# A change to a kernel

A Trainium2 kernel in raw Bass. Each change is traced through the code before it is run; then its result is given, and at the end why.

## The inputs

The reference program's inputs, by name, type and shape:

~~~text
x: float32 [16, 128, 128]
ctx_1024: float32 [16, 128, 128]
L0_attn_gamma1: float32 [128]
L0_attn_beta1: float32 [128]
L0_attn_wq: float32 [128, 16, 8]
L0_attn_wk: float32 [128, 16, 8]
L0_attn_wv: float32 [128, 16, 8]
L0_attn_wo: float32 [16, 8, 128]
L0_attn_w1: float32 [128, 512]
L0_attn_b1: float32 [512]
L0_attn_w2: float32 [512, 128]
L0_attn_b2: float32 [128]
L0_xattn_q_w: float32 [128, 128]
L0_xattn_q_b: float32 [128]
L0_xattn_kv_w: float32 [256, 128]
L0_xattn_kv_b: float32 [256]
L0_xattn_qn_w: float32 [8]
L0_xattn_qn_b: float32 [8]
L0_xattn_kn_w: float32 [8]
L0_xattn_kn_b: float32 [8]
L0_xattn_out_w: float32 [128, 128]
L0_xattn_out_b: float32 [128]
L0_ffn_W1: float32 [8, 128, 512]
L0_ffn_b1: float32 [8, 512]
L0_ffn_W2: float32 [8, 512, 128]
L0_ffn_b2: float32 [8, 128]
~~~

## The kernel

This version passes the check below. Parts that the changes do not touch are left out, as marked.

~~~python
from contextlib import ExitStack
import numpy as np
import concourse.bass as bass
from concourse import mybir
F32 = mybir.dt.float32
BF16 = mybir.dt.bfloat16
I32 = mybir.dt.int32
U32 = mybir.dt.uint32
ALU = mybir.AluOpType
ACT = mybir.ActivationFunctionType
AX = mybir.AxisListType
P = 128
B = 16
H = 16
HD = 8
GB = 4
G = B // GB
W = GB * P
NTOK = B * P
NF = 4
NE = 8
SLOTS = B + NE - 1
AHEAD = 2
EARLY = 4
REGION = P + NTOK
ROW = P + 4
STAB = 0.001
LN_EXP = "natural_log_exp_and_others"
# ... lines 29 to 38 left out
CONSTS = ("ident", "center", "mean8", "same_head", "rotate", "cos", "sin", "lower", "ones", "row0")
SMALL = 416
def constants():
# ... lines 42 to 48 left out
    scale = HD ** -0.5
# ... lines 50 to 72 left out
def decoder_layer(nc, x, ctx_in, attn_w, w1, w2, col_params, row_params, xw, eW1, eb1, eW2, eb2, consts, ones_row,
# ... lines 74 to 76 left out
    out_rows = out.rearrange("b s e -> (b s) e")
    with ExitStack() as ctx:
        def sb(name, shape, dt=F32):
            return ctx.enter_context(nc.sbuf_tensor(name, shape, dt))
        def sem(name):
            return ctx.enter_context(nc.semaphore(name))
        X = sb("X", [P, NTOK])
        N = sb("N", [P, NTOK])
        LNT = sb("LNT", [P, NTOK])
        QP = sb("QP", [P, NTOK])
        KP = sb("KP", [P, NTOK])
        V = sb("V", [P, NTOK])
        ADD = sb("ADD", [P, NTOK])
        CTX = sb("CTX", [P, NTOK])
        KVS = sb("KVS", [P, B, P + H])
        PART = sb("PART", [P, 2, 3, W], BF16)
# ... lines 93 to 112 left out
        XS = kpk_f[:, 0:(SLOTS + 1) * ROW].rearrange("p (s r) -> p s r", r=ROW)
        XST = qpk_f[:, 0:(SLOTS + 1) * P]
        HE = kpk_f[:, (SLOTS + 1) * ROW:(SLOTS + 1) * ROW + 2 * NF * P].rearrange("p (c t) -> p c t", c=2 * NF)
        XE = PART[:, :, :, :].rearrange("p a n w -> p (a n w)").bitcast(F32)[:, 0:EARLY * ROW].rearrange("p (s r) -> p s r", r=ROW)
        XET = qpk_f[:, (SLOTS + 1) * P:(SLOTS + 1) * P + EARLY * P]
        early_at = (SLOTS + 1) * ROW + 2 * NF * P
        HEE = [kpk_f[:, early_at + n * 2 * NF * P:early_at + (n + 1) * 2 * NF * P].rearrange("p (c t) -> p c t", c=2 * NF) for n in range(2)]
        RESE, OUTNE, XBSE = (qpk_f[:, 4096 + n * EARLY * P:4096 + (n + 1) * EARLY * P].rearrange("p (s e) -> p s e", e=P) for n in range(3))
        C = sb("C", [P, len(CONSTS) * P + SMALL])
# ... lines 122 to 127 left out
        slot_no = C[:, len(CONSTS) * P + 192:len(CONSTS) * P + 192 + SLOTS + 1]
        slot_end = C[:, len(CONSTS) * P + 224:len(CONSTS) * P + 224 + SLOTS + 1]
# ... lines 130 to 146 left out
        EB2P = LNT[:, 0:NE * P].rearrange("p (e d) -> p e d", e=NE)
# ... lines 148 to 155 left out
        rti = sb("rti", [P, 2, B], I32)
# ... lines 157 to 165 left out
        first = sb("first", [P, NE + 1])
        later = V[:, 3 * W:3 * W + (SLOTS + 1) * (NE - 1)].rearrange("p (t e) -> p t e", e=NE - 1)
        skipped = V[:, W:W + 2 * (SLOTS + 1) * (NE - 1)].rearrange("p (a t e) -> p a t e", a=2, e=NE - 1)
        skip = sb("skip", [P, 2, NE - 1])
        free = sb("free", [P, NE])
        slot_at = sb("slot_at", [P, 3, SLOTS + 1])
        cnti = sb("cnti", [P, NE + 1], I32)
        rowi = sb("rowi", [P, SLOTS + 1], I32)
        fill = XW[:, :, :].rearrange("p n e -> p (n e)")[:, 0:ROW]
        XC = ADD[:, 4 * P:5 * P]
# ... lines 176 to 186 stand in the diff
        slot_from = sb("slot_from", [P, SLOTS + 1])
        class_step = sb("class_step", [P, NE - 1])
        estE = sb("estE", [P, EARLY, 6])
        emvE = sb("emvE", [P, EARLY, 4])
        tokE = sb("tokE", [P, EARLY], U32)
        est = sb("est", [P, 6])
        emv = sb("emv", [P, 4])
        tok_next = sb("tok_next", [P, 1], U32)
        tok_u = sb("tok_u", [P, 1], U32)
        ps = ctx.enter_context(nc.psum_tensor("ps", [P, 8, W], F32))
# ... lines 197 to 267 left out
        s_rt = sem("s_rt"); s_rt_pool = sem("s_rt_pool")
        s_oh = sem("s_oh"); s_rank = sem("s_rank")
        s_ranked = sem("s_ranked"); s_pos = sem("s_pos"); s_cnt = sem("s_cnt")
        s_fillm = sem("s_fillm"); s_sort = sem("s_sort"); s_pad = sem("s_pad"); s_rows = sem("s_rows"); s_xs = [sem(f"s_xs{n}") for n in range(AHEAD + 1)]; s_landed = sem("s_landed"); s_xc = sem("s_xc")
        s_xsT = sem("s_xsT"); s_xst = sem("s_xst")
        s_sort_early = sem("s_sort_early"); s_early = sem("s_early"); s_xe = sem("s_xe");
        s_hE = sem("s_hE"); s_haE = sem("s_haE"); s_yE = sem("s_yE"); s_xbE = sem("s_xbE")
        s_emvE = sem("s_emvE"); s_outE = sem("s_outE")
        s_eb2 = sem("s_eb2")
        s_h = sem("s_h"); s_ha = sem("s_ha"); s_hb = sem("s_hb"); s_ye = sem("s_ye")
        s_xb = sem("s_xb"); s_res = sem("s_res"); s_est = sem("s_est"); s_emv = sem("s_emv")
        s_elv = sem("s_elv"); s_ers = sem("s_ers"); s_outn = sem("s_outn")
        s_next = sem("s_next"); s_out = sem("s_out")
        def registers(values, engine, low, high):
# ... lines 282 to 288 stand in the diff
            xv = x.rearrange("b s e -> s b e")
            for g in range(G):
                sp.dma_start(rows_of(X, g), xv[:, g * GB:(g + 1) * GB, :]).then_inc(ld_x[g], 16)
                if g == 0:
                    sp.dma_start(C[:, 0:2 * P], consts[:, 0:2 * P]).then_inc(ld_mats, 16)
            sp.dma_start(cols[:, 0:12], col_params).then_inc(ld_small, 16)
            sp.dma_start(CTX[:, :].rearrange("p (b e) -> p b e", b=B), ctx_in.rearrange("b s e -> s b e")).then_inc(ld_ctx, 16)
            sp.dma_start(WA[:, :, :], attn_w.rearrange("n e f -> e n f")).then_inc(ld_attn, 16)
            sp.dma_start(XW[:, :, :], xw.rearrange("n o i -> o n i")).then_inc(ld_xw, 16)
            sp.dma_start(C[:, 2 * P:], consts[:, 2 * P:]).then_inc(ld_const, 16)
            sp.dma_start(rows[:, :, :], row_params[None, :, :].to_broadcast([P, 3, P])).then_inc(ld_rows, 16)
            sp.dma_start(W1[:, :], w1).then_inc(ld_ffn, 16)
            sp.dma_start(W2[:, :, :], w2.rearrange("(c p) e -> p c e", p=P)).then_inc(ld_ffn, 16)
            for r in (KROWS, HALF + KROWS):
                sp.dma_start(KPK[r:r + 1, :, :], ones_row).then_inc(ld_ones, 16)
            def write_parts(t, g):
                for n in range(3):
                    sp.wait_ge((s_hi, s_mid, s_lo)[n][t], g + 1)
                    for m in [m for m, part in enumerate((TERMS_K, TERMS_Q)[t]) if part == n]:
                        sp.dma_start(packed_scr[t][:, :, m, :, cs(g)].rearrange("r d i s -> (r d) i s"), PART[:, g % 2, n, :]).then_inc(s_scr[t][g % 2], 16)
            def read_packed(t, g):
                sp.wait_ge(s_scr[t][g % 2], 16 * len(TERMS_K) * (g // 2 + 1))
                if t == 1 and g == 1:
                    sp.wait_ge(s_f2, 3)
                for r in range(2):
                    sp.dma_start((KPK, QPK)[t][HALF * r:HALF * r + KROWS, :, cs(g)],
                                 packed_scr[t][r].rearrange("d m i s -> (d m) i s")[:, :, cs(g)]).then_inc(s_pack[t][g], 16)
            sp.wait_ge(s_fillm, 2)
            sp.dma_start(sorted_scr.rearrange("(h r) c -> r h c", r=REGION)[0:P], fill[:, None, :].to_broadcast([P, NE, ROW])).then_inc(s_pad, 16)
# ... lines 318 to 322 left out
            sp.wait_ge(s_n8[0], G)
            sp.wait_ge(s_kc, G)
            sp.wait_ge(s_v2, G)
            sp.dma_start(EB1[:, :, :], eb1).then_inc(ld_exp, 16)
            sp.dma_start(EW1[:, :, :], eW1.rearrange("e d f -> d e f")).then_inc(ld_exp, 16)
# ... lines 328 to 330 left out
            sp.wait_ge(s_f2, G)
            eW2_rows = eW2.rearrange("e (c p) d -> p e c d", p=P)
            sp.dma_start(EW2[:, 0:NE // 2, :, :], eW2_rows[:, 0:NE // 2]).then_inc(ld_exp, 16)
            sp.wait_ge(s_early, 1)
            early = registers(early_rowi[0:1, :], mybir.EngineType.SP, 0, NTOK)
            sp.wait_ge(s_pad, 16)
            sp.wait_ge(s_sort_early, 16 * 2 * GB)
            for n in range(EARLY):
# ... lines 339 to 355 stand in the diff
            for n in range(SLOTS + 1 - AHEAD, SLOTS + 1):
                relay(n)
        @block.tensor
        def _(pe):
            mm = nc.tensor.matmul
            def transposes(bank, src, g, done, k=GB):
                for j in range(k):
                    last = nc.tensor.transpose(ps[:, bank, j * P:(j + 1) * P], blk(src, g * GB + j), K["ident"])
                last.then_inc(done, 1)
            def keep_clock(n, bank=7):
                for _ in range(n):
# ... lines 367 to 649 left out
            def project(g):
                pe.wait_ge(s_oTs, g + 1)
                pe.wait_ge(s_on, min(GB * (g + 1) + 1, B))
                for j in range(GB):
                    last = mm(ps[:, 4, j * P:(j + 1) * P], blk(QP, g * GB + j), XWT[:, 3, :], start=True, stop=True)
                last.then_inc(s_pr, 1)
# ... lines 656 to 680 left out
            for u in range(4 * B):
# ... lines 682 to 698 left out
                if r == 2 and b > GB and b % GB == 2:
                    project(b // GB - 1)
# ... lines 701 to 716 left out
            def early_transposes():
                pe.wait_ge(s_xe, 16 * EARLY)
                for n in range(EARLY):
                    last = nc.tensor.transpose(ps[:, 5, n * P:(n + 1) * P], XE[:, n, 0:P], K["ident"])
                last.then_inc(s_oT, 1)
            def early_up(n):
                for c in range(2 * NF):
                    if n >= 1 and c % 2 == 0:
                        pe.wait_ge(s_haE, NF * (n - 1) + c // 2 + 1)
                    last = mm(ps[:, c // 2, (c % 2) * P:(c % 2 + 1) * P], EW1[:, c // NF, (c % NF) * P:(c % NF + 1) * P],
# ... lines 727 to 744 stand in the diff
            early_up(0)
            early_up(1)
            early_down(0)
            pe.wait_ge(s_ranked, G - 1)
            ranks(G - 1)
# ... lines 750 to 759 stand in the diff
            for h in range(NE):
                if h == NE // 2 - 1:
                    pe.wait_ge(ld_exp2, 16)
                with pe.Fori(reg[h], reg[h + 1]) as t:
                    pe.wait_ge(s_xst, t + 1)
                    for c in range(2 * NF):
                        e = (h + c // NF) % NE
                        last = mm(ps[:, c // 2, (c % 2) * P:(c % 2 + 1) * P], EW1[:, e, (c % NF) * P:(c % NF + 1) * P],
                                  XST[:, bass.ds(t * P, P)], start=True, stop=True)
# ... lines 769 to 772 left out
                    pe.wait_ge(s_res, t + 1)
# ... lines 774 to 778 left out
                    last.then_inc(s_ye, 1)
        @block.scalar
        def _(act):
            A = nc.scalar.activation
            def inv_std(n, g, eps):
                act.wait_ge(s_mv, G * n + g + 1)
                b = slice(g * GB, (g + 1) * GB)
                A(lnv[:, n, b], mv[:, n, b, 1], ACT.Ln, bias=eps).then_inc(s_lnv, 1)
                act.wait_ge(s_lnv, G * n + g + 1)
                A(rstd[:, n, b], lnv[:, n, b], ACT.Exp, scale=-0.5).then_inc(s_rstd, 1)
            nc.scalar.preload_act_table_set(LN_EXP)
            for g in range(G):
                inv_std(0, g, 1e-6)
            def affine_T(n, g):
                act.wait_ge(s_nT, G * n + g + 1)
                A(LNT[:, cs(g)], ps[:, g % 2, :], ACT.Identity, bias=BETA, scale=GAMMA).then_inc(s_lnT[n], 1)
            def square(t, g, done_mm, bias):
                act.wait_ge(done_mm, g + 1)
                if t == 1:
                    A(V[:, cs(g)], ps[:, head_bank(t, g), :], ACT.Identity, bias=bias)
                A(SQ[t][:, cs(g)], ps[:, head_bank(t, g), :], ACT.Square, bias=bias).then_inc(s_sq[t], 1)
            def head_inv_std(t, g):
                act.wait_ge(s_var[t], g + 1)
                A(RS[t][:, cs(g)], ps[:, var_bank(t, g), :], ACT.Ln, bias=1e-6).then_inc(s_lv[t], 1)
                act.wait_ge(s_lv[t], g + 1)
                A(RS[t][:, cs(g)], RS[t][:, cs(g)], ACT.Exp, scale=-0.5).then_inc(s_rs[t], 1)
            def high_part(t, g):
# ... lines 806 to 810 left out
                nc.scalar.copy(PART[:, g % 2, 0, :], (KN, ADD)[t][:, cs(g)]).then_inc(s_hi[t], 1)
# ... lines 812 to 856 left out
            def gelu_rows(g):
                act.wait_ge(s_f2, g + 1)
                A(LNT[:, cs(g)], ps[:, 2 + g % 2, :], ACT.Gelu, bias=B2C).then_inc(s_g2, 1)
            for g in range(G + 1):
# ... lines 861 to 867 left out
                if g < G:
                    for c in range(NF):
# ... lines 870 to 872 left out
                        A(HT[g % 2][:, c, :], ps[:, 4 + c, :], ACT.Gelu, bias=B1C[:, c:c + 1]).then_inc(s_g1, 1)
# ... lines 874 to 883 left out
                if g == G:
                    nc.scalar.preload_act_table_set(LN_EXP)
# ... lines 886 to 891 left out
            nc.scalar.preload_act_table_set(LN_EXP)
            def negate_max(b):
# ... lines 894 to 896 left out
                A(NEGM[:, b % RING, :], ps[0:H, 7, 0:P], ACT.Copy, scale=-1.0).then_inc(s_negm, 1)
# ... lines 898 to 921 left out
            def inv_std_x2(g):
                act.wait_ge(s_y2, g + 1)
                b = slice(g * GB, (g + 1) * GB)
                A(lnv[:, 3, b], mv[:, 3, b, 1], ACT.Ln, bias=1e-5).then_inc(s_elv, 1)
                act.wait_ge(s_elv, g + 1)
                A(rstd[:, 3, b], lnv[:, 3, b], ACT.Exp, scale=-0.5).then_inc(s_ers, 1)
            for u in range(4 * B):
# ... lines 929 to 932 left out
                A(EXPS[:, u % 4, :], ps[:, 2 + u % 2, :], ACT.Exp).then_inc(s_exp, 1)
# ... lines 934 to 942 left out
                    negate_max(b + 2)
                if r == 2 and b >= 1:
                    copy_results(b - 1)
                if r == 3 and b > GB and b % GB == 1:
                    copy_oT(b // GB - 1)
                if r == 1 and b >= 2 * GB and b % GB == 0:
                    inv_std_x2(b // GB - 2)
# ... lines 950 to 955 stand in the diff
                    act.wait_ge(s_yE, n - 1)
                for k in range(NF):
                    act.wait_ge(s_hE, NF * n + k + 1)
# ... lines 959 to 984 stand in the diff
                    for k in range(2):
                        act.wait_ge(s_h, t * 4 + k + 1)
                        for c in (2 * k, 2 * k + 1):
# ... lines 988 to 997 stand in the diff
            n_st = [0]
            def mean_var(src, n, g, done):
                for j in range(GB):
                    b = g * GB + j
                    nc.vector.bn_stats(st[:, b, :], src(b)).then_inc(s_st, 1)
                    n_st[0] += 1
                for j in range(GB):
                    b = g * GB + j
                    dve.wait_ge(s_st, n_st[0] - GB + 1 + j)
                    last = nc.vector.bn_aggr(mv[:, n, b, :], st[:, b, :])
                last.then_inc(done, 1)
            def normalise(dst, src, n, g, ready, done):
                dve.wait_ge(ready, G * (n % 3) + g + 1)
                for j in range(GB):
                    b = g * GB + j
                    last = ts(dst(b), src(b), mv[:, n, b, 0:1], rstd[:, n, b:b + 1], ALU.subtract, ALU.mult)
                last.then_inc(done, 1)
            for g in range(G + 1):
                if g < G:
                    dve.wait_ge(ld_x[g], 16)
                    mean_var(lambda b: blk(X, b), 0, g, s_mv)
                if g >= 1:
                    normalise(lambda b: blk(N, b), lambda b: blk(X, b), 0, g - 1, s_rstd, s_norm)
            for g in range(G):
                dve.wait_ge(s_q, g + 1)
                ts(QP[:, cs(g)], ps[:, 2 + g % 2, :], 0.0, STAB, ALU.max, ALU.add).then_inc(s_qp, 1)
                dve.wait_ge(s_kv, g + 1)
                ts(KP[:, cs(g)].rearrange("p (n j e) -> p n j e", n=2, j=2), kv_rows(g)[:, :, :, 0, :], 0.0, STAB, ALU.max, ALU.add).then_inc(s_kp, 1)
            def head_norm(t, g, bias):
                dve.wait_ge(s_rs[t], g + 1)
                if t == 0:
                    stt(out=KN[:, cs(g)], in0=ps[:, head_bank(t, g), :], scalar=bias, in1=KS[:, cs(g)],
                        op0=ALU.add, op1=ALU.mult).then_inc(s_n8[t], 1)
                else:
                    tt(V[:, cs(g)], V[:, cs(g)], KP[:, cs(g)], ALU.mult).then_inc(s_n8[t], 1)
# ... lines 1033 to 1046 left out
            for g in range(G):
# ... lines 1048 to 1051 left out
                tt(o[:, :, :, 0:P], kvs_rows(g)[:, :, :, 0:P], K["same_head"][:, None, None, :].to_broadcast([P, 2, 2, P]), ALU.mult)
                tt(o[:, :, :, P:P + H], kvs_rows(g)[:, :, :, P:P + 1].to_broadcast([P, 2, 2, H]),
                   head_mask[:, None, None, :].to_broadcast([P, 2, 2, H]), ALU.mult).then_inc(s_kvsm, 1)
            head_norm(0, 0, KBC)
            for g in range(G):
# ... lines 1057 to 1063 left out
                for j in range(GB):
# ... lines 1065 to 1067 left out
                    last = tt(blk(KP, b).rearrange("p (h d) -> p h d", d=HD), o.rearrange("p (h d) -> p h d", d=HD),
                              RD[:, b, :][:, :, None].to_broadcast([P, H, HD]), ALU.mult)
                last.then_inc(s_att, 1)
            head_norm(0, 1, KBC)
            for g in range(G):
# ... lines 1073 to 1075 left out
                tt(ADD[:, cs(g)], ps[:, 2 + g % 2, :], X[:, cs(g)], ALU.add).then_inc(s_add, 1)
# ... lines 1077 to 1083 left out
            def first_sum(g):
                dve.wait_ge(s_yT, g + 1)
                dve.wait_ge(s_2x, g + 1)
                tt(LNT[:, cs(g)], ps[:, 2 + g % 2, :], X[:, cs(g)], ALU.add).then_inc(s_y, 1)
# ... lines 1088 to 1091 left out
            def times_sin(g):
                dve.wait_ge(s_rot, g + 1)
                tt(QP[:, cs(g)].rearrange("p (b s) -> p b s", b=GB), bank_rows(rot_bank(g)),
                   K["sin"][:, None, :].to_broadcast([P, GB, P]), ALU.mult).then_inc(s_t2, 1)
            def add_rotation(g):
# ... lines 1097 to 1100 left out
                tt(ADD[:, cs(g)], ADD[:, cs(g)], QP[:, cs(g)], ALU.add).then_inc(s_qh, 1)
# ... lines 1102 to 1112 left out
            def maxima(u):
# ... lines 1114 to 1119 left out
                nc.vector.tensor_reduce(M[:, b % RING, c:c + 4], bank_rows(u % 2), AX.X, ALU.max).then_inc(s_max, 1)
            def attention_rows(b):
# ... lines 1122 to 1125 left out
                tt(blk(KP, b).rearrange("p (j f a d) -> p f j a d", j=4, f=2, a=2), o[:, :, :, :, 0:HD],
                   RD[:, b, :].rearrange("p (f j a) -> p f j a", f=2, j=4)[:, :, :, :, None].to_broadcast([P, 2, 4, 2, HD]), ALU.mult).then_inc(s_on, 1)
            def add_x1(g):
                dve.wait_ge(s_pr, g + 1)
                dve.wait_ge(s_x1b, g + 1)
                tt(N[:, cs(g)], ps[:, 4, :], X[:, cs(g)], ALU.add).then_inc(s_y, 1)
                dve.wait_ge(s_y, G + g + 1)
            def row_stats(g, j):
                b = g * GB + j
                nc.vector.bn_stats(st[:, b, :], blk(N, b)).then_inc(s_st, 1)
                n_st[0] += 1
                if j == GB - 1:
                    dve.wait_ge(s_st, n_st[0])
                    for b in range(g * GB, (g + 1) * GB):
                        last = nc.vector.bn_aggr(mv[:, 3, b, :], st[:, b, :])
                    last.then_inc(s_y2, 1)
            def normalise_x2(g):
                normalise(lambda b: X2[:, b, 0:P], lambda b: blk(N, b), 3, g, s_ers, s_x2v)
            steps = [0]
            def step(ins):
                steps[0] += 1
                ins.then_inc(s_rt, 1)
                dve.wait_ge(s_rt, steps[0])
            def experts(g):
                bs = slice(g * GB, (g + 1) * GB)
                SUM, WHOLE = (rt[:, n, bs] for n in range(2))
                dve.wait_ge(s_ers, g + 1)
                step(tt(two[:, :, :], rows_of(N, g)[:, :, 0:2], mv[:, 3, bs, 0:1].to_broadcast([P, GB, 2]), ALU.subtract))
                step(tt(two[:, :, :], two[:, :, :], rstd[:, 3, bs][:, :, None].to_broadcast([P, GB, 2]), ALU.mult))
                step(tt(SUM, two[:, :, 0], two[:, :, 1], ALU.add))
                step(tt(above[:, :, :], SUM[:, :, None].to_broadcast([P, GB, 2 * BOUND]),
                        whole_at[:, None, :].to_broadcast([P, GB, 2 * BOUND]), ALU.is_ge))
                step(nc.vector.tensor_reduce(WHOLE, above[:, :, :], AX.X, ALU.add))
                step(tt(above[:, :, :].rearrange("p b (e m) -> p b e m", e=NE),
                        WHOLE[:, :, None, None].to_broadcast([P, GB, NE, 2 * BOUND // NE]),
                        same_expert[:, None, :, :].to_broadcast([P, GB, NE, 2 * BOUND // NE]), ALU.is_equal))
                step(nc.vector.tensor_reduce(OH[:, bs, :], above[:, :, :].rearrange("p b (e m) -> p b e m", e=NE), AX.X, ALU.add))
            def count_experts(g):
                dve.wait_ge(s_oh, g)
                for b in range(g * GB, (g + 1) * GB - 1):
                    step(tt(CUM[:, b + 1, :], CUM[:, b, :], OH[:, b, :], ALU.add))
# ... lines 1167 to 1169 left out
            def place(g):
                bs = slice(g * GB, (g + 1) * GB)
                HH = rt[:, 6, bs]
                dve.wait_ge(s_rank, g + 1)
                if g >= 1:
                    dve.wait_ge(s_pos, g)
                tt(rank[:, :, :], ps[:, 7, 0:GB * NE].rearrange("p (b e) -> p b e", e=NE), OH[:, bs, :],
                   ALU.mult).then_inc(s_ranked, 1)
                dve.wait_ge(s_ranked, g + 1)
                step(nc.vector.tensor_reduce(HH, rank[:, :, :], AX.X, ALU.add))
                nc.vector.tensor_copy(posu[:, bs], HH).then_inc(s_pos, 1)
            def early_table():
                nc.vector.memset(early_rows[:, :], 0.0)
                step(ts(early_end[:, :], ps[:, 7, (GB + 1) * NE:(GB + 1) * NE + 1], -float(P), None, ALU.add))
                step(ts(early_row[:, :], slot_end[:, 0:EARLY], early_end[:, 0:1], None, ALU.min))
                nc.vector.tensor_copy(early_rowi[:, :], early_row[:, :]).then_inc(s_early, 1)
                step(ts(early_whole[:, :], slot_end[:, 0:EARLY], early_end[:, 0:1], None, ALU.is_le))
# ... lines 1187 to 1195 left out
            for u in range(4 * B):
# ... lines 1197 to 1209 left out
                if u == 4 * (3 * GB + 3):
                    mean_var(lambda b: blk(N, b), 3, 2, s_y2)
                if u == 4 * 3 * GB:
                    place(0)
                if u == 4 * (3 * GB + 1) + 1:
                    experts(1)
                    count_experts(1)
                    normalise_x2(1)
# ... lines 1218 to 1231 stand in the diff
            place(G - 1)
            step(nc.vector.tensor_copy(free[:, :], ps[:, 7, GB * NE:(GB + 1) * NE]))
            step(ts(early_late[:, :], slot_end[:, 1:EARLY + 1], float(P), free[:, 0:1], ALU.add, ALU.is_le))
            step(tt(early_late[:, :], early_late[:, :], early_whole[:, :], ALU.mult))
# ... lines 1236 to 1242 stand in the diff
            tt(skip[:, 1, :], free[:, 1:NE], free[:, 0:NE - 1], ALU.subtract)
            step(nc.vector.tensor_reduce(cnt[:, 0, :], more[:, :, :], AX.X, ALU.add))
            nc.vector.memset(first[:, :], 0.0)
            step(ts(cnt[:, 0, :], cnt[:, 0, :], 1.0, None, ALU.add))
            stt(out=skip[:, 0, :], in0=cnt[:, 0, 0:NE - 1], scalar=-float(P), in1=class_step[:, :], op0=ALU.mult, op1=ALU.add)
# ... lines 1248 to 1312 stand in the diff
            nc.gpsimd.memset(V1[:, :, P:P + 1], 1.0).then_inc(s_v1, 1)
            nc.gpsimd.memset(VA[0][:, :], 0.0).then_inc(s_va1, 1)
            nc.gpsimd.memset(VA[1], 0.0).then_inc(s_va1, 1)
            pool.wait_ge(s_va1, 2)
            for n in range(2):
                for a in range(2):
                    c = 2 * a * (HD + 1) + HD
                    nc.gpsimd.memset(VAUG[n][:, :, :, c:c + 1], 1.0).then_inc(s_va1, 1)
# ... lines 1321 to 1323 left out
            def low(t, g, src, rest):
                pool.wait_ge(s_hi[t], g + 1)
                tt(rest[:, cs(g)], src[:, cs(g)], PART[:, g % 2, 0, :], ALU.subtract).then_inc(s_r1[t], 1)
                pool.wait_ge(s_mid[t], g + 1)
                tt(PART[:, g % 2, 2, :], rest[:, cs(g)], PART[:, g % 2, 1, :], ALU.subtract).then_inc(s_lo[t], 1)
            def key_parts(g):
                pool.wait_ge(s_n8[0], g + 1)
                ts(KN[:, cs(g)], KN[:, cs(g)], KNW, KNB, ALU.mult, ALU.add).then_inc(s_aff[0], 1)
# ... lines 1332 to 1334 left out
            for g in range(G):
                pool.wait_ge(s_add, g + 1)
                tt(X[:, cs(g)], X[:, cs(g)], ADD[:, cs(g)], ALU.add).then_inc(s_2x, 1)
            key_parts(2)
            key_parts(3)
            def x1_plus_bias(g):
                pool.wait_ge(s_norm, G * 2 + g + 1)
                tt(rows_of(X, g), rows_of(N, g), rows[:, 2, :][:, None, :].to_broadcast([P, GB, P]), ALU.add).then_inc(s_x1b, 1)
            def query_affine(g):
                pool.wait_ge(s_n8[1], g + 1)
                ts(V[:, cs(g)], V[:, cs(g)], QNW, QNB, ALU.mult, ALU.add).then_inc(s_aff[1], 1)
                pool.wait_ge(s_aff[1], g + 1)
                tt(rows_of(ADD, g), rows_of(V, g), K["cos"][:, None, :].to_broadcast([P, GB, P]), ALU.mult).then_inc(s_t1, 1)
# ... lines 1348 to 1350 left out
            low(1, 0, ADD, KP)
            query_affine(1)
            low(1, 1, ADD, KP)
            query_affine(2)
            query_affine(3)
            low(1, 2, ADD, KP)
            low(1, 3, ADD, KP)
# ... lines 1358 to 1362 left out
            nc.gpsimd.tensor_copy(X2[:, :, P:ROW], token_no[:, :, None].to_broadcast([P, B, ROW - P]))
            pool.wait_ge(s_qc, G)
            pool.dma_start(EB2, eb2[None, :, :].to_broadcast([P, NE, P])).then_inc(s_out, 16)
            pool.wait_ge(s_out, 16)
            tt(EB2P[:, 0:NE - 1, :], EB2[:, 0:NE - 1, :], EB2[:, 1:NE, :], ALU.add)
            tt(EB2P[:, NE - 1, :], EB2[:, NE - 1, :], EB2[:, 0, :], ALU.add).then_inc(s_eb2, 1)
            pool.wait_ge(s_eb2, 1)
            ts(EB2P[:, :, :], EB2P[:, :, :], 0.5, 1.0, ALU.mult, ALU.mult).then_inc(s_eb2, 1)
# ... lines 1371 to 1375 left out
            def normalise_rows(g):
                pool.wait_ge(s_ers, g + 1)
                for j in range(GB):
                    b = g * GB + j
                    last = ts(X2[:, b, 0:P], blk(N, b), mv[:, 3, b, 0:1], rstd[:, 3, b:b + 1], ALU.subtract, ALU.mult)
                last.then_inc(s_x2, 1)
            def route_first():
# ... lines 1383 to 1388 left out
                pool_step(ts(SIGN, SUM, 0.0, 2.0, ALU.is_ge, ALU.mult))
                pool_step(ts(SIGN, SIGN, -1.0, 1.0, ALU.add, ALU.mult))
                pool_step(tt(MAG, SUM, SIGN, ALU.mult))
                pool_step(nc.gpsimd.tensor_copy(whole, MAG))
                pool_step(nc.gpsimd.tensor_copy(NEAR, whole))
                pool_step(tt(UP, NEAR, MAG, ALU.subtract))
                pool_step(ts(UP, UP, 0.0, 1.0, ALU.is_gt, ALU.mult))
                pool_step(tt(NEAR, NEAR, UP, ALU.subtract))
                pool_step(tt(HH, NEAR, SIGN, ALU.mult))
                pool_step(ts(MAG, HH, 1.0 / NE, 4.0, ALU.mult, ALU.add))
                pool_step(nc.gpsimd.tensor_copy(whole, MAG))
                pool_step(nc.gpsimd.tensor_copy(NEAR, whole))
                pool_step(tt(MAG, MAG, NEAR, ALU.subtract))
                pool_step(ts(UP, MAG, 0.0, float(NE), ALU.is_lt, ALU.mult))
                pool_step(ts(MAG, MAG, float(NE), 1.0, ALU.mult, ALU.mult))
                pool_step(tt(HH, MAG, UP, ALU.add))
                pool_step(tt(OH[:, bs, :], HH[:, :, None].to_broadcast([P, GB, NE]), expert_no[:, None, :].to_broadcast([P, GB, NE]),
                             ALU.subtract))
                pool_step(ts(OH[:, bs, :], OH[:, bs, :], 0.0, 1.0, ALU.is_equal, ALU.mult))
# ... lines 1408 to 1413 left out
            def scatter(g):
                pool.wait_ge(s_pos, g + 1)
                pool.wait_ge((s_x2, s_x2v)[g % 2], g // 2 + 1)
                for b in range(g * GB, (g + 1) * GB):
                    if g == 0:
                        pool.wait_ge(s_sc, 50 + 2 * b)
                    pool.indirect_dma_start(sorted_scr, bass.IndirectOffsetOnAxis(ap=posu[:, b:b + 1], axis=0),
                                            X2[:, b, :], None).then_inc(s_sort_early if g < 2 else s_sort, 16)
            normalise_rows(0)
            route_first()
            scatter(0)
            scatter(1)
            normalise_rows(2)
            scatter(2)
            scatter(3)
# ... lines 1429 to 1439 stand in the diff
            nc.gpsimd.memset(tok_next[:, :], int(NO_TOKEN)).then_inc(s_next, 1)
            def slot_out(n):
                pool.wait_ge(s_cnt, 1)
                pool.wait_ge(s_outn, n)
# ... lines 1444 to 1451 stand in the diff
                with pool.Fori(reg[h], reg[h + 1]) as t:
                    pool.wait_ge(s_xsT, t + 1)
                    pool.wait_ge(s_res, t + 1)
# ... lines 1455 to 1463 stand in the diff
def kernel(**inputs):
    import numpy as _np
    import concourse.bacc as _bacc
    from concourse import mybir as _mybir
    from concourse.bass_utils import run_bass_kernel_spmd as _run
    nc = _bacc.Bacc("TRN2", target_bir_lowering=False, num_devices=1)
    arrays, args = {}, []
# ... lines 1471 to 1485 left out
    give("in_col_params_dram", _np.stack(
        [a["L0_attn_gamma1"], a["L0_attn_beta1"], a["L0_xattn_q_b"], kv_b[:P]]
        + [per_head(a[f"L0_xattn_{n}"]) for n in ("qn_w", "qn_b", "kn_w", "kn_b")]
        + list(a["L0_attn_b1"].reshape(NF, P)), 1))
    give("in_row_params_dram", _np.stack([a["L0_attn_b2"], kv_b[P:], a["L0_xattn_out_b"]]))
    kv_w = a["L0_xattn_kv_w"]
    place = _np.arange(H)
    head = 8 * (place % 4 // 2) + 2 * (place // 4) + place % 2
# ... lines 1494 to 1501 left out
    args.append(nc.dram_tensor("out_0_dram", (B, P, P), F32, kind="ExternalOutput").ap())
# ... lines 1503 to 1505 left out
~~~

## The check

Each version is built for the chip and then run in the instruction-level simulator with its race detector on. The run must end, and the outputs must be finite and agree with the reference within bounds. A version can fail by a data race, a semaphore race, a deadlock, NaN or inf, wrong values, a read of memory that it has not written, or a refusal by the build. The simulator fills memory that was never written with NaN and refuses most reads of bytes that still belong to an earlier tile.

## Change 1, to the kernel above

~~~diff
--- before.py
+++ after.py
@@ -176,11 +176,14 @@
         XBS = ADD[:, 0:P]
         RES = ADD[:, P:3 * P].rearrange("p (a e) -> p a e", a=2)
         OUTN = ADD[:, 3 * P:4 * P]
+        OUTL = ADD[:, 5 * P:6 * P]
         early_end = sb("early_end", [P, 1])
         early_row = sb("early_row", [P, EARLY])
         early_rowi = sb("early_rowi", [P, EARLY], I32)
         early_whole = sb("early_whole", [P, EARLY])
         early_late = sb("early_late", [P, EARLY])
+        first_row = sb("first_row", [P, 1])
+        first_rowi = sb("first_rowi", [P, 1], I32)
         early_skip = sb("early_skip", [P, EARLY])
         early_rows = sb("early_rows", [P, NE])
         free_late = sb("free_late", [P, NE])
@@ -282,7 +285,11 @@
             return nc.values_load_multi_w_load_instructions(
                 values, engines=[engine], min_val=low, max_val=high)[1]
         def first_slots(engine):
-            return registers(cnti[0:1, :], engine, 0, SLOTS)
+            return [0] + class_ends(engine, 1, NE + 1)
+        def class_ends(engine, a, b):
+            return list(registers(cnti[0:1, a:b], engine, 0, SLOTS))
+        def early_done(h):
+            return min(max(h - 1, 0), EARLY)
         block = ctx.enter_context(nc.Block())
         @block.sync
         def _(sp):
@@ -339,17 +346,19 @@
                 sp.dma_start(XE[:, n, :], sorted_scr[bass.ds(early[n], P), :]).then_inc(s_xe, 16)
             sp.wait_ge(s_pv, 4 * B)
             sp.dma_start(EW2[:, NE // 2:NE, :, :], eW2_rows[:, NE // 2:NE]).then_inc(ld_exp2, 16)
-            sp.wait_ge(s_rows, 1)
             def slot_rows(first, last):
                 return registers(rowi[0:1, first:last], mybir.EngineType.SP, 0, NE * REGION - P)
             def relay(n):
                 sp.wait_ge(s_xs[n % (AHEAD + 1)], 16 * (n // (AHEAD + 1) + 1))
                 sp.sem_inc(s_landed, 1)
-            row = slot_rows(0, 3)
+            sp.wait_ge(s_early, 3)
+            row = registers(first_rowi[0:1, :], mybir.EngineType.SP, 0, NE * REGION - P)
             sp.wait_ge(s_sort, 16 * 2 * GB)
             sp.wait_ge(s_sc, 4 * B)
             for n in range(SLOTS + 1):
-                at = row[n] if n < 3 else slot_rows(n, n + 1)[0]
+                if n == 1:
+                    sp.wait_ge(s_rows, 1)
+                at = row[0] if n == 0 else slot_rows(n, n + 1)[0]
                 sp.dma_start(XS[:, n, :], sorted_scr[bass.ds(at, P), :]).then_inc(s_xs[n % (AHEAD + 1)], 16)
                 if n >= AHEAD:
                     relay(n - AHEAD)
@@ -727,18 +736,21 @@
                               XET[:, n * P:(n + 1) * P], start=True, stop=True)
                     if c % 2 == 1:
                         last.then_inc(s_hE, 1)
+            reg = [0]
             def early_down(n):
                 for c in range(2 * NF):
                     if c % 2 == 0:
                         pe.wait_ge(s_haE, NF * n + c // 2 + 1)
                     last = mm(ps[:, 6, n * P:(n + 1) * P], HEE[n % 2][:, c, :], EW2[:, c // NF, c % NF, :],
                               start=(c == 0), stop=(c == 2 * NF - 1))
-                last.then_inc(s_yE, 1)
+                    if n >= EARLY - 2 and c % 2 == 1:
+                        reg.extend(class_ends(mybir.EngineType.PE, len(reg), len(reg) + 1))
+                last.then_inc(s_yE if n < EARLY - 1 else s_ye, 1)
+            early_transposes()
+            project(G - 1)
             pe.wait_ge(s_ranked, G - 2)
             pe.wait_ge(s_early, 1)
             ranks(G - 2)
-            early_transposes()
-            project(G - 1)
             pe.wait_ge(ld_exp, 16 * 3)
             pe.wait_ge(s_exp, 4 * B)
             pe.wait_ge(s_oTs, G + 1)
@@ -750,10 +762,9 @@
             early_up(2)
             early_down(1)
             early_up(3)
+            pe.wait_ge(s_cnt, 1)
             early_down(2)
             early_down(3)
-            pe.wait_ge(s_cnt, 1)
-            reg = first_slots(mybir.EngineType.PE)
             pe.wait_ge(s_on, B)
             pe.wait_ge(s_xc, 1)
             nc.tensor.transpose(ps[:, 5, 0:P], XC, K["ident"]).then_inc(s_xsT, 1)
@@ -950,6 +961,7 @@
                 if u == 4 * (3 * GB + 3) + 2:
                     inv_std_x2(2)
             copy_results(B - 1)
+            nc.scalar.preload_act_table_set(LN_EXP)
             copy_oT(G - 1)
             def early_relu(n):
                 if n >= 2:
@@ -959,26 +971,26 @@
                     for c in (2 * k, 2 * k + 1):
                         last = A(HEE[n % 2][:, c, :], ps[:, k, (c % 2) * P:(c % 2 + 1) * P], ACT.Relu, bias=EB1[:, c // NF, c % NF:c % NF + 1])
                     last.then_inc(s_haE, 1)
+                    if n == 0 and k == NF - 2:
+                        inv_std_x2(G - 1)
             act.wait_ge(s_oT, G + 1)
             nc.scalar.copy(XET, ps[:, 5, :]).then_inc(s_oTs, 1)
             act.wait_ge(ld_exp, 16 * 3)
-            early_relu(0)
-            inv_std_x2(G - 1)
-            for n in range(1, EARLY):
+            for n in range(EARLY):
                 early_relu(n)
-            nc.scalar.preload_act_table_set(LN_EXP)
             act.wait_ge(s_cnt, 1)
             reg = first_slots(mybir.EngineType.Activation)
             act.wait_ge(s_xsT, 1)
             nc.scalar.copy(XST[:, 0:P], ps[:, 5, 0:P]).then_inc(s_xst, 1)
-            act.wait_ge(s_emvE, 1)
-            A(emvE[:, :, 2], emvE[:, :, 1], ACT.Ln, bias=1e-5).then_inc(s_elv, 1)
-            act.wait_ge(s_elv, G + 1)
-            A(emvE[:, :, 3], emvE[:, :, 2], ACT.Exp, scale=-0.5).then_inc(s_ers, 1)
-            def slot_inv_std(t):
+            def early_inv_std(n):
+                act.wait_ge(s_emvE, n + 1)
+                A(emvE[:, n, 2:3], emvE[:, n, 1:2], ACT.Ln, bias=1e-5).then_inc(s_elv, 1)
+                act.wait_ge(s_elv, reg[n + 2] + G + n + 1)
+                A(emvE[:, n, 3:4], emvE[:, n, 2:3], ACT.Exp, scale=-0.5).then_inc(s_ers, 1)
+            def slot_inv_std(t, h):
                 act.wait_ge(s_emv, t + 1)
                 A(emv[:, 2:3], emv[:, 1:2], ACT.Ln, bias=1e-5).then_inc(s_elv, 1)
-                act.wait_ge(s_elv, t + G + 2)
+                act.wait_ge(s_elv, t + G + 1 + early_done(h))
                 A(emv[:, 3:4], emv[:, 2:3], ACT.Exp, scale=-0.5).then_inc(s_ers, 1)
             for h in range(NE):
                 with act.Fori(reg[h], reg[h + 1]) as t:
@@ -988,10 +1000,12 @@
                             last = A(HE[:, c, :], ps[:, k, (c % 2) * P:(c % 2 + 1) * P], ACT.Relu, bias=EB1[:, h, c:c + 1])
                         last.then_inc(s_ha, 1)
                         if k == 0:
-                            slot_inv_std(t)
+                            slot_inv_std(t, h)
                     act.wait_ge(s_xsT, t + 2)
                     nc.scalar.copy(XST[:, bass.ds((t + 1) * P, P)], ps[:, 5, 0:P]).then_inc(s_xst, 1)
-            slot_inv_std(reg[NE])
+                if 1 <= h <= EARLY:
+                    early_inv_std(h - 1)
+            slot_inv_std(reg[NE], NE)
         @block.vector
         def _(dve):
             ts, tt, stt = nc.vector.tensor_scalar, nc.vector.tensor_tensor, nc.vector.scalar_tensor_tensor
@@ -1218,14 +1232,13 @@
                 if u == 4 * (3 * GB + 2) + 1:
                     place(1)
                     early_table()
-                if u == 4 * B - 1:
-                    experts(2)
             attention_rows(B - 2)
             attention_rows(B - 1)
+            experts(2)
             count_experts(2)
-            place(G - 2)
             add_x1(G - 1)
             mean_var(lambda b: blk(N, b), 3, G - 1, s_y2)
+            place(G - 2)
             experts(G - 1)
             count_experts(G - 1)
             normalise_x2(G - 1)
@@ -1236,7 +1249,9 @@
             ts(early_skip[:, :], early_late[:, :], -NO_TOKEN, NO_TOKEN, ALU.mult, ALU.add).then_inc(s_early, 1)
             step(nc.vector.tensor_reduce(early_rows[:, 0:1], early_late[:, :], AX.X, ALU.add))
             step(ts(early_rows[:, 0:1], early_rows[:, 0:1], float(P), None, ALU.mult))
-            ts(slot_from[:, :], slot_end, early_rows[:, 0:1], None, ALU.add)
+            step(ts(slot_from[:, :], slot_end, early_rows[:, 0:1], None, ALU.add))
+            step(stt(out=first_row[:, :], in0=free[:, 0:1], scalar=-float(P), in1=slot_from[:, 0:1], op0=ALU.add, op1=ALU.min))
+            nc.vector.tensor_copy(first_rowi[:, :], first_row[:, :]).then_inc(s_early, 1)
             ts(class_step[:, :], early_rows[:, 0:NE - 1], -1.0, float(REGION), ALU.mult, ALU.add)
             step(tt(free_late[:, :], ps[:, 7, GB * NE:(GB + 1) * NE], early_rows[:, :], ALU.subtract))
             step(tt(more[:, :, :], free_late[:, :, None].to_broadcast([P, NE, B - 1]), thresholds, ALU.is_gt))
@@ -1248,65 +1263,84 @@
             step(tt(summed[:, :, :], cnt[:, 0, :][:, None, :].to_broadcast([P, NE, NE]), up_to, ALU.mult))
             step(nc.vector.tensor_reduce(first[:, 1:NE + 1], summed[:, :, :], AX.X, ALU.add))
             nc.vector.tensor_copy(cnti[:, :], first[:, :]).then_inc(s_cnt, 1)
-            step(tt(later[:, :, :], slot_no[:, :, None].to_broadcast([P, SLOTS + 1, NE - 1]),
-                    first[:, 1:NE][:, None, :].to_broadcast([P, SLOTS + 1, NE - 1]), ALU.is_ge))
+            reg = [0]
+            def next_class_end(n):
+                for _ in range(n):
+                    reg.extend(class_ends(mybir.EngineType.DVE, len(reg), len(reg) + 1))
+            tt(later[:, :, :], slot_no[:, :, None].to_broadcast([P, SLOTS + 1, NE - 1]),
+               first[:, 1:NE][:, None, :].to_broadcast([P, SLOTS + 1, NE - 1]), ALU.is_ge).then_inc(s_rt, 1)
+            steps[0] += 1
+            dve.wait_ge(s_cnt, 1)
+            next_class_end(1)
+            dve.wait_ge(s_rt, steps[0])
             for a in range(2):
-                step(tt(skipped[:, a], later[:, :, :], skip[:, a, :][:, None, :].to_broadcast([P, SLOTS + 1, NE - 1]), ALU.mult))
+                last = tt(skipped[:, a], later[:, :, :], skip[:, a, :][:, None, :].to_broadcast([P, SLOTS + 1, NE - 1]), ALU.mult)
+            last.then_inc(s_rt, 1)
+            steps[0] += 1
+            next_class_end(2)
+            dve.wait_ge(s_rt, steps[0])
             for a in range(2):
-                step(nc.vector.tensor_reduce(slot_at[:, a, :], skipped[:, a], AX.X, ALU.add))
-            step(tt(slot_at[:, 0, :], slot_at[:, 0, :], slot_from[:, :], ALU.add))
+                last = nc.vector.tensor_reduce(slot_at[:, a, :], skipped[:, a], AX.X, ALU.add)
+            last.then_inc(s_rt, 1)
+            steps[0] += 1
+            next_class_end(2)
+            dve.wait_ge(s_rt, steps[0])
+            tt(slot_at[:, 0, :], slot_at[:, 0, :], slot_from[:, :], ALU.add)
             step(ts(slot_at[:, 1, :], slot_at[:, 1, :], free[:, 0:1], -float(P), ALU.add, ALU.add))
             step(tt(slot_at[:, 2, :], slot_at[:, 0, :], slot_at[:, 1, :], ALU.min))
             nc.vector.tensor_copy(rowi[:, :], slot_at[:, 2, :]).then_inc(s_rows, 1)
+            next_class_end(NE - 5)
             def row_to_transpose(t):
                 dve.wait_ge(s_landed, t + 1)
                 dve.wait_ge(s_xsT, t)
                 nc.vector.tensor_copy(XC, XS[:, bass.ds(t, 1), 0:P].rearrange("p a e -> p (a e)")).then_inc(s_xc, 1)
             dve.wait_ge(ld_exp, 16 * 3)
-            dve.wait_ge(s_cnt, 1)
-            nc.vector.memset(RES[:, 0, :], 0.0).then_inc(s_res, 1)
-            nc.vector.memset(emv[:, :], 0.0).then_inc(s_emv, 1)
-            reg = first_slots(mybir.EngineType.DVE)
             dve.wait_ge(s_landed, 1)
             nc.vector.tensor_copy(XC, XS[:, 0, 0:P]).then_inc(s_xc, 1)
-            dve.wait_ge(s_yE, EARLY)
-            dve.wait_ge(s_xbE, 1)
-            step(stt(out=RESE, in0=ps[:, 6, :].rearrange("p (s e) -> p s e", e=P), scalar=0.5, in1=XBSE, op0=ALU.mult, op1=ALU.add))
-            for n in range(EARLY):
-                last = nc.vector.bn_stats(estE[:, n, :], RESE[:, n, :])
-            step(last)
-            for n in range(EARLY):
-                last = nc.vector.bn_aggr(emvE[:, n, 0:2], estE[:, n, :])
-            last.then_inc(s_emvE, 1)
-            dve.wait_ge(s_ers, G + 1)
-            for n in range(EARLY):
-                last = ts(OUTNE[:, n, :], RESE[:, n, :], emvE[:, n, 0:1], emvE[:, n, 3:4], ALU.subtract, ALU.mult)
-            last.then_inc(s_emvE, 1)
-            def slot_norm(t):
-                dve.wait_ge(s_ers, t + G + 2)
-                dve.wait_ge(s_out, t * 16 + 16)
-                dve.wait_ge(s_next, t + 1)
-                nc.vector.tensor_copy(tok_u[:, :], tok_next[:, :])
-                ts(OUTN[:, :], RES[:, 0, :], emv[:, 0:1], emv[:, 3:4], ALU.subtract, ALU.mult).then_inc(s_outn, 1)
+            def early_sum(n):
+                dve.wait_ge(s_ye, 1)
+                dve.wait_ge(s_xbE, n + 3)
+                step(stt(out=RESE[:, n, :], in0=ps[:, 6, n * P:(n + 1) * P], scalar=0.5, in1=XBSE[:, n, :], op0=ALU.mult, op1=ALU.add))
+                step(nc.vector.bn_stats(estE[:, n, :], RESE[:, n, :]))
+                nc.vector.bn_aggr(emvE[:, n, 0:2], estE[:, n, :]).then_inc(s_emvE, 1)
+            def early_norm(n):
+                dve.wait_ge(s_emvE, EARLY)
+                dve.wait_ge(s_ers, reg[n + 2] + G + n + 1)
+                ts(OUTNE[:, n, :], RESE[:, n, :], emvE[:, n, 0:1], emvE[:, n, 3:4], ALU.subtract, ALU.mult).then_inc(s_emvE, 1)
+            def slot_sum(t):
+                dve.wait_ge(s_ye, t + 1)
+                dve.wait_ge(s_xb, t + 1)
+                stt(out=RES[:, 0, :], in0=ps[:, 4, 0:P], scalar=0.5, in1=XBS[:, :], op0=ALU.mult, op1=ALU.add).then_inc(s_res, 1)
+                dve.wait_ge(s_res, t + 1)
+                nc.vector.bn_stats(est[:, :], RES[:, 0, :]).then_inc(s_est, 1)
+                dve.wait_ge(s_cnt, 1)
+                dve.wait_ge(s_est, t + 1)
+                nc.vector.bn_aggr(emv[:, 0:2], est[:, :]).then_inc(s_emv, 1)
+            def slot_norm(t, h):
+                dve.wait_ge(s_ers, t + G + 1 + early_done(h))
+                if h < NE:
+                    dve.wait_ge(s_out, t * 16 + 16)
+                    dve.wait_ge(s_next, t + 1)
+                    nc.vector.tensor_copy(tok_u[:, :], tok_next[:, :])
+                ts(OUTN if h < NE else OUTL, RES[:, 0, :], emv[:, 0:1], emv[:, 3:4], ALU.subtract, ALU.mult).then_inc(s_outn, 1)
+                if h < NE:
+                    dve.wait_ge(s_outn, t + 1)
             for h in range(NE):
                 with dve.Fori(reg[h], reg[h + 1]) as t:
+                    slot_sum(t)
                     row_to_transpose(t + 1)
                     for k in range(2):
                         dve.wait_ge(s_h, t * 4 + k + 3)
                         for c in (2 * k, 2 * k + 1):
                             last = ts(HE[:, NF + c, :], ps[:, 2 + k, (c % 2) * P:(c % 2 + 1) * P], EB1[:, (h + 1) % NE, c:c + 1], 0.0, ALU.add, ALU.max)
                         last.then_inc(s_hb, 1)
-                    slot_norm(t)
-                    dve.wait_ge(s_ye, t + 1)
-                    dve.wait_ge(s_xb, t + 1)
-                    dve.wait_ge(s_outn, t + 1)
-                    stt(out=RES[:, 0, :], in0=ps[:, 4, 0:P], scalar=0.5, in1=XBS[:, :], op0=ALU.mult, op1=ALU.add).then_inc(s_res, 1)
-                    dve.wait_ge(s_res, t + 2)
-                    nc.vector.bn_stats(est[:, :], RES[:, 0, :]).then_inc(s_est, 1)
-                    dve.wait_ge(s_cnt, 1)
-                    dve.wait_ge(s_est, t + 1)
-                    nc.vector.bn_aggr(emv[:, 0:2], est[:, :]).then_inc(s_emv, 1)
-            slot_norm(reg[NE])
+                    slot_norm(t, h)
+                if h < EARLY:
+                    early_sum(h)
+                if EARLY - 1 <= h < NE - 1:
+                    early_norm(h - EARLY + 1)
+            slot_sum(reg[NE])
+            slot_norm(reg[NE], NE)
         @block.gpsimd
         def _(pool):
             ts, tt = nc.gpsimd.tensor_scalar, nc.gpsimd.tensor_tensor
@@ -1429,11 +1463,14 @@
             pool.wait_ge(s_eb2, 2)
             pool.wait_ge(s_xe, 16 * EARLY)
             pool.wait_ge(s_sc, 4 * B)
-            tt(XBSE, XE[:, :, 0:P], EB2P[:, 0, :][:, None, :].to_broadcast([P, EARLY, P]), ALU.add).then_inc(s_xbE, 1)
+            def early_input(n):
+                tt(XBSE[:, n, :], XE[:, n, 0:P], EB2P[:, 0, :], ALU.add).then_inc(s_xbE, 1)
             pool.wait_ge(s_early, 2)
             tt(early_skip[:, :], XE[:, :, P], early_skip[:, :], ALU.add).then_inc(s_xbE, 1)
-            pool.wait_ge(s_xbE, 2)
+            pool.wait_ge(s_xbE, 1)
             nc.gpsimd.tensor_copy(tokE[:, :], early_skip[:, :]).then_inc(s_xbE, 1)
+            early_input(0)
+            nc.gpsimd.memset(XBS, 0.0).then_inc(s_xb, 1)
             pool.wait_ge(s_cnt, 1)
             last_row = pool.to_reg(NTOK - 1)
             reg = first_slots(mybir.EngineType.Pool)
@@ -1444,8 +1481,8 @@
                 pool.indirect_dma_start(out_rows, bass.IndirectOffsetOnAxis(ap=tok_u[:, 0:1], axis=0),
                                         OUTN[:, :], None, bounds_check=last_row, oob_is_err=False).then_inc(s_out, 16)
             def early_out(n):
-                pool.wait_ge(s_xbE, 3)
-                pool.wait_ge(s_emvE, 2)
+                pool.wait_ge(s_xbE, 2)
+                pool.wait_ge(s_emvE, EARLY + n + 1)
                 pool.indirect_dma_start(out_rows, bass.IndirectOffsetOnAxis(ap=tokE[:, n:n + 1], axis=0),
                                         OUTNE[:, n, :], None, bounds_check=last_row, oob_is_err=False).then_inc(s_outE, 16)
             for h in range(NE):
@@ -1455,9 +1492,16 @@
                     tt(XBS[:, :], XS[:, bass.ds(t, 1), 0:P].rearrange("p a e -> p (a e)"), EB2P[:, h, :], ALU.add).then_inc(s_xb, 1)
                     slot_out(t + 1)
                     nc.gpsimd.tensor_copy(tok_next[:, :], XS[:, bass.ds(t, 1), P:P + 1].rearrange("p a e -> p (a e)")).then_inc(s_next, 1)
-                if h < EARLY:
-                    early_out(h)
-            slot_out(pool.to_reg(reg[NE] + 1))
+                if h < EARLY - 1:
+                    early_input(h + 1)
+                if EARLY - 1 <= h < NE - 1:
+                    early_out(h - EARLY + 1)
+            n = pool.to_reg(reg[NE] + 1)
+            pool.wait_ge(s_cnt, 1)
+            pool.wait_ge(s_next, n)
+            pool.wait_ge(s_outn, n)
+            pool.indirect_dma_start(out_rows, bass.IndirectOffsetOnAxis(ap=tok_next[:, 0:1], axis=0),
+                                    OUTL, None, bounds_check=last_row, oob_is_err=False).then_inc(s_out, 16)
             pool.wait_ge(s_cnt, 1)
             pool.wait_ge(s_out, reg[NE] * 16 + 32)
             pool.wait_ge(s_outE, 16 * EARLY)
~~~

### Trace

1. Hunks in order.
- Setup: `OUTL` = ADD[:, 5P:6P], plus `first_row` and `first_rowi`. `first_slots` becomes `[0]` plus eight loads, and `class_ends` and `early_done` are new.
- SP: slot 0's row comes from `first_rowi` after `s_early` 3; `s_rows` is awaited at n == 1.
- PE: `early_transposes` and `project(3)` move before `ranks(2)`. Registers load inside `early_down(2)` and `early_down(3)`, and `early_down(3)` increments `s_ye`.
- ACT: the table preload moves up, `inv_std_x2(3)` sits inside `early_relu(0)`, and early Ln/Exp are per slot after classes 1 to 4.
- DVE: experts(2) and place(2) move, `first_row` is added, register loads interleave, and the memsets of RES and emv go. `slot_sum` leads each trip; `early_sum` and `early_norm` run between classes.
- Pool: `early_input` per slot, XBS memset, `early_out` later, last store from OUTL with `tok_next`.

2. Register lists. DVE: 1, then +1, +2, +2, +(NE-5)=3, giving 9. PE: `n >= EARLY - 2 and c % 2 == 1` gives 4 loads for each of n=2,3, so 1+8=9. `reg[NE]` exists on both. PE waits `s_cnt` 1 before `early_down(2)`; DVE waits it before its first load. `reg.extend` does not rebind the name.

3. Does PE's new order form a cycle? `early_transposes` needs `s_xe` 64, hence place(1), `early_table` (u=57) and scatters 0 and 1; none needs `ranks(2)`. `project(3)` needs `s_on` 16, from `attention_rows(15)`, which precedes experts(2). DVE then runs experts(2), count, `add_x1(3)` (needs `s_pr` 4, already issued), stats, and place(2) (needs `ranks(2)`, next on PE). ACT's `inv_std_x2(3)` needs `s_y2` 4, which needs `s_pr` 4 and nothing from `early_relu(0)`, so `early_relu(0)` is not stuck. DVE experts(3) needs `s_ers` 4, which needs `early_up(0)`, issued after `ranks(2)`. `s_cnt` then needs `ranks(3)`, issued before PE's wait on it. The chain is acyclic.

4. Does `project(3)` overwrite bank 4 before `add_x1(2)` reads it? In the old order `ranks(2)` stood ahead of it too. `project(3)` itself waits for `s_on` 16, which comes from an instruction later on DVE than `add_x1(2)`, which precedes u=60 and waits for its own `s_y`. Ordered. For bank 5, the old order did not wait for the last two `attention_rows` or for `copy_oT(3)` in printed lines either; the source bank of `copy_oT` is left out.

5. SP's slot 0. For slot 0, `later` is 0 since each class has cnt >= 1, so the row is min(slot_from[0], free[0]-P). The new `stt` computes free[0] + (-P), min slot_from[0]: equal. `slot_from` is now stepped before it, and `first_row` before its int copy. `s_early` counts 1 table, 2 skip, 3 first_rowi, all from DVE; waits are 1 (PE, SP), 2 (Pool) and 3 (SP). XS lies over KPK; SP still waits `s_sc` 4B and `s_sort` before the DMA.

6. First trip, t=0. DVE `slot_sum(0)` waits `s_ye` 1 (`early_down(3)`) and `s_xb` 1 (memset). It reads bank 4, which holds `project(3)`'s finite output, because `early_up` uses banks 0-3 and `early_down` bank 6. RES is written whole; `s_res`=1, `s_est`=1, `s_emv`=1. The removed memsets are therefore not missed: bn_aggr writes emv 0:2 and ACT writes columns 2 and 3. PE waits `s_res` 1, writes bank 4, `s_ye`=2. Pool waits `s_res` 1, writes XBS, `s_xb`=2. DVE `slot_norm(0)` waits `s_ers` 5, `s_out` 16, `s_next` 1; `s_outn`=1. The dummy goes out with NO_TOKEN and is dropped by the bounds check.

7. Middle trip t. `slot_sum(t)` needs `s_ye` t+1 and `s_xb` t+1, from trip t-1. RES reuse is guarded by `dve.wait_ge(s_outn, t + 1)` at the end of `slot_norm`. ACT's reads of emv end before `s_ers`, which DVE awaits before the next `slot_sum`. PE's down pass on t waits `s_res` t+1, so bank 4 is not overwritten under the DVE read. `row_to_transpose(t+1)` now follows `slot_sum(t)`, which depends on trip t-1 of PE and Pool; no cycle.

8. `s_ers` totals. ACT emits early n after class n+1. Before class h that is max(h-1,0), capped at 4, which is `early_done(h)`. Slot t in class h is number G+t+1+early_done(h). Early n is number G+reg[n+2]+n+1. For h=5: 4. Final: reg[8]+G+1+4. `s_elv` matches, because `inv_std_x2(3)` comes earlier.

9. Early path. `s_xbE`: skip 1, tokE 2, input n is n+3; `early_sum(n)` waits n+3 and `early_out` waits 2. Input h+1 follows class h on Pool, before DVE's `early_sum(h+1)`. `s_emvE`: sums reach 1..4, norms 5..8; norm n runs after class n+3, after all sums. ACT's `early_inv_std(n)` waits n+1, supplied after DVE's class n. `early_out(n)` waits 5+n. `s_yE` reaches 3, and ACT's greatest wait is 2. Bank 6's last writer precedes `s_ye` 1.

10. ACT tables. The loop already used Relu under `LN_EXP`, and the Trainium skill's ScalarE activation page says cheap functions appear in every set. Moving the preload up is harmless.

11. Last store. DVE `slot_sum(reg[8])` waits `s_ye` and `s_xb` reg[8]+1, both reached. OUTL is disjoint from XBS, RES, OUTN and XC. Pool waits `s_next` reg[8]+1 (1 plus reg[8] copies) and `s_outn` reg[8]+1. The index `tok_next` is not rewritten. `s_out` ends at 16+16*(reg[8]+1) = 16*reg[8]+32, matching the drain.

12. What went with the removed `s_out` wait? The final `slot_norm` used to wait for the preceding store. Now the stores of slots reg[8]-2 and reg[8]-1 may both be in flight. Rows are clamped by `slot_at[:, 2, :]` = min(start, free-P), so a class's last slot can repeat rows of the one before it, and the two scatters can name the same `out` rows. The Trainium skill's DMA page says two DMAs on one queue are not ordered. The values written are identical, since token, expert and arithmetic are the same, so the output cannot differ. Whether the detector compares indirect destinations is not shown. `early_out` and `slot_out` scatters into `out_rows` were already unordered with each other, so a whole-tensor comparison is not applied; a comparison by actual rows remains possible. This stays open as the one residual risk.

13. Weighing. Counts, buffer reuse and start-up values all close, and no deadlock or unwritten read was found. The riskiest new access for values is `slot_sum(0)` on bank 4 and XBS, closed by `s_ye` 1 and the memset's `s_xb` 1. The remaining exposure is the overlap of the last two output scatters, a possible B. The forecast is that the version passes.

Verdict before the run: it passes the check (chance of passing: 66 in 100).

### Result

The version failed with a data race.

~~~text
RaceCondition: Single-core race (core 0)
WRITE(out_0_dram) without proper synchronization with prior op WRITE(out_0_dram) that updates s_out to 272, but this WRITE only waited on s_out >= 256. Both are SDMA packets (numbered per (queue, engine) ring, over the whole run, in the order their producers registered them): prior is packet #36 on SWDGE queue 0 (qPoolDynamic) engine 9; current is packet #37 on SWDGE queue 0 (qPoolDynamic) engine 0: different SDMA engines of one queue, and nothing but a waited semaphore orders packets across engines. Remedy: wait the earlier DMA's semaphore before issuing the later one, or keep every packet of [cut]
Prior Instruction I-5794 :  PL DMACopy wait:S[s_outn]>=R[Pool_tmp_5781] out=[dt.float32@out_0_dram_set:[[128, 2048], [1, 128]]] in=[dt.float32@ADD_set+384:[[2048, 128], [1, 128]], dt.uint32@tok_u_set:[[1, 128], [1, 1]], R[Pool_val_2047_5489]] queue=qPoolDynamic mode=Copy oob_is_err=False cce_op=AluOpType.bypass single_packet=False ant_dge_precooked=False  update:S[s_out]+=16
Current Instruction I-5809 :  PL DMACopy wait:S[s_outn]>=R[Pool_tmp_5804] out=[dt.float32@out_0_dram_set:[[128, 2048], [1, 128]]] in=[dt.float32@ADD_set+640:[[2048, 128], [1, 128]], dt.uint32@tok_next_set:[[1, 128], [1, 1]], R[Pool_val_2047_5489]] queue=qPoolDynamic mode=Copy oob_is_err=False cce_op=AluOpType.bypass single_packet=False ant_dge_precooked=False  update:S[s_out]+=16
~~~

## Trying a fix

Step 12 names this fault. With reg[NE] = 16, the prior store brings `s_out` to 272. Its inherited wait is 256, from `slot_norm(15)`; the OUTL store adds none. It needs `s_out` at reg[NE] * 16 + 16. Waiting on Pool leaves the final `slot_norm` free.

~~~diff
--- before.py
+++ after.py
@@ -1499,4 +1499,5 @@
             n = pool.to_reg(reg[NE] + 1)
             pool.wait_ge(s_cnt, 1)
+            pool.wait_ge(s_out, reg[NE] * 16 + 16)
             pool.wait_ge(s_next, n)
             pool.wait_ge(s_outn, n)
~~~

The initial EB2 load and the 16 loop stores give 17 * 16 = 272, so the wait counts every earlier `s_out` increment and none of its own store. The drain still ends at 288. None of the counted increments depends on Pool passing the new wait, so no deadlock arises. Earlier slot stores are chained by DVE's waits. The remaining risk is another fault that this error hid, such as in the early stores or final reads. Chance of passing: 86 in 100.

The patched version passed the check.

The pass confirms that the missing order was Pool's wait for the last loop store; the patched version was not run on a chip. The patch cures the race. It gives up the overlap of the last two stores, while the final `slot_norm` still writes `OUTL` without waiting for `s_out`. Running DVE's `s_out` wait for `h == NE` too would likely also serve, but would hold that write back; no run tried it.

## Why change 1 failed

The rule, in the message and on the Trainium skill's DMA page, is that only a waited semaphore orders DMAs across engines. In the passing kernel `slot_norm(reg[NE])` ran `dve.wait_ge(s_out, t * 16 + 16)`, and Pool inherited that wait through `s_outn`. A separate source buffer does not order the destination. Both stores would likely write the same token's same result, so a chip would likely keep right values (not run).

The trace in hindsight. Step 12 found the pair: the removed `s_out` wait, the last two slot stores and the rows they can share. It then argued that "the output cannot differ", and step 13 weighed the overlap as a residual risk under a forecast of a pass. Equal values do not settle it, since the check fails a version for a data race whatever the values are.

Step 12 also left the checker's grain open. The unordered `early_out` and `slot_out` stores in the passing kernel argue against a comparison of whole tensors, but not against one of actual rows, and step 12 had just shown that rows may repeat.

The count in step 11, 16*reg[8]+32, is right, but it is awaited only after both stores have been issued and orders nothing between them. The patched version waits for the count without the last store, 16*reg[8]+16, before issuing that store.

To carry over. When a last trip is given its own source buffer and the wait on the previous store is dropped, check whether that wait also ordered two scatters into the same DRAM rows. Equal values do not excuse the overlap under a race detector.
